# A change to a kernel

A Trainium2 kernel in Tile for eight cores. Each change is traced through the code before it is run; then its result is given, and at the end why.

## The inputs

From the reference program:

~~~python
kernel_name = 'mk_perceiver_d1_seqx_r4_c825d0'
~~~

The reference program's inputs, by name, type and shape, before any split over the cores:

~~~text
x: bfloat16 [32, 32, 1024]
ctx_4096: bfloat16 [32, 257, 1024]
L0_xattn_Wq: bfloat16 [1024, 1024]
L0_xattn_Wk: bfloat16 [1024, 256]
L0_xattn_Wv: bfloat16 [1024, 256]
L0_xattn_Wo: bfloat16 [1024, 1024]
L0_attn_eta: bfloat16 [1]
L0_ffn_gate_w: bfloat16 [1024, 8]
L0_ffn_expert_w: bfloat16 [8, 1024, 1024]
~~~

## The kernel

This version passes the check below.

~~~python
from contextlib import ExitStack
import numpy as np
import ml_dtypes
import concourse.bass as bass
from concourse import mybir
FP = mybir.dt.float32
BF = mybir.dt.bfloat16
ALU = mybir.AluOpType
ACT = mybir.ActivationFunctionType
AX = mybir.AxisListType
GROUPS = [list(range(8))]
SCALE = 32 ** -0.5
EPS = 1e-5
WARM = 22
def input_shard_spec():
    core = ("core_a", "core_b", "hbm")
    return {"x": (core, None, None), "ctx_4096": (core, None, None)}
def kernel(tc, ins, outs):
    nc = tc.nc
    x, ctx = ins["x"], ins["ctx_4096"]
    wq, wk, wv, wo = (ins["L0_xattn_W" + c] for c in "qkvo")
    eta, gw, ew = ins["L0_attn_eta"], ins["L0_ffn_gate_w"], ins["L0_ffn_expert_w"]
    out = outs[0][:].rearrange("b s d -> (b s) d")
    x2d = x[:].rearrange("b s d -> (b s) d")
    bf = ml_dtypes.bfloat16
    ident_d = nc.inline_tensor(np.eye(128).astype(bf), name="ident_c")
    vm = np.zeros((128, 2, 8), np.float32)
    for p in range(128):
        for j in range(2):
            vm[p, j, 4 * j + p // 32] = 1
    vm_d = nc.inline_tensor(vm.reshape(128, 16).astype(bf), name="vm_c")
    dm = np.full((128, 128), 1e30, np.float32)
    for b in range(4):
        dm[b * 32:b * 32 + 32, b * 32:b * 32 + 32] = 0
    dm_d = nc.inline_tensor(dm.astype(bf), name="dm_c")
    slot_d = nc.inline_tensor(np.tile(np.arange(128) - 128.0, (128, 1)).astype(bf), name="slot_c")
    upper_d = nc.inline_tensor(np.triu(np.ones((128, 128)), 1).astype(bf), name="upper_c")
    iota_d = nc.inline_tensor(np.tile(np.arange(8, dtype=np.float32), (128, 1)), name="iota_c")
    ctx_stack = ExitStack()
    E = mybir.EngineType
    with ctx_stack:
        def pool(name, bufs=1, side="left"):
            return ctx_stack.enter_context(tc.sbuf_pool(name=name, bufs=bufs, side=side))
        cp = pool("const")
        mp = pool("mid")
        def pair(p, shape, dt, name):
            return [p.tile(shape, dt, name=f"{name}{h}") for h in range(2)]
        attn_stack = ExitStack()
        ep = attn_stack.enter_context(tc.sbuf_pool(name="early", bufs=1, side="right"))
        wp = attn_stack.enter_context(tc.sbuf_pool(name="work", bufs=2, side="right"))
        front_stack = ExitStack()
        fp = front_stack.enter_context(tc.sbuf_pool(name="front", bufs=1, side="left"))
        ps_stack = ExitStack()
        pp = ps_stack.enter_context(tc.psum_pool(name="ps", bufs=1))
        xs = mp.tile([128, 1024], BF, name="xs")
        ident = cp.tile([128, 128], BF, name="ident")
        cl = ep.tile([4, 1024], BF, name="cl", tag="cl")
        vmask = cp.tile([128, 2, 8], BF, name="vmask")
        dmt = cp.tile([128, 128], BF, name="dmt")
        iota = cp.tile([128, 8], FP, name="iota")
        slot = cp.tile([128, 128], BF, name="slot")
        upper = cp.tile([128, 128], BF, name="upper")
        ones = cp.tile([128, 128], BF, name="ones")
        nc.vector.memset(ones[:], 1.0)
        gws = cp.tile([128, 8, 9], BF, name="gws")
        nc.vector.memset(gws[:, :, 8], 1.0 / 1024)
        etab = cp.tile([128, 1], BF, name="etab")
        epst = cp.tile([128, 1], FP, name="epst")
        wos = mp.tile([128, 8, 1024], BF, name="wos")
        wes = [mp.tile([128, 8, 8, 256], BF, name=f"we{c}") for c in range(2)]
        ewv = ew[:].rearrange("e (kt p) n -> p e kt n", p=128)
        wkv = fp.tile([128, 2, 8, 256], BF, name="wkv")
        wqs = fp.tile([128, 8, 1024], BF, name="wqs")
        cT = [fp.tile([128, 8, 256], BF, name=f"cT{b}") for b in range(4)]
        wqv = wq[:].rearrange("(kt p) n -> p kt n", p=128)
        nc.scalar.dma_start(out=wkv[:, 0], in_=wk[:].rearrange("(kt p) n -> p kt n", p=128))
        nc.scalar.dma_start(out=wkv[:, 1], in_=wv[:].rearrange("(kt p) n -> p kt n", p=128))
        nc.gpsimd.dma_start(out=ident[:], in_=ident_d[:])
        nc.gpsimd.dma_start(out=xs[:], in_=x2d[:, :])
        nc.gpsimd.dma_start(out=cl[:], in_=ctx[:, 256, :])
        nc.gpsimd.dma_start(out=vmask[:], in_=vm_d[:].rearrange("p (j g) -> p j g", j=2))
        nc.scalar.preload_act_table_set("natural_log_exp_and_others")
        for b in range(4):
            nc.sync.dma_start_transpose(out=cT[b][:], in_=ctx[b, 0:256, :])
            if b == 1:
                for j in range(2):
                    nc.sync.dma_start(out=wqs[:, :, j * 512:(j + 1) * 512], in_=wqv[:, :, j * 512:(j + 1) * 512])
        nc.sync.dma_start(out=dmt[:], in_=dm_d[:])
        nc.sync.dma_start(out=iota[:], in_=iota_d[:])
        nc.sync.dma_start(out=slot[:], in_=slot_d[:])
        nc.sync.dma_start(out=upper[:], in_=upper_d[:])
        nc.sync.dma_start(out=gws[:, :, 0:8], in_=gw[:].rearrange("(kt p) e -> p kt e", p=128))
        nc.sync.dma_start(out=etab[:], in_=eta[:].unsqueeze(0).to_broadcast([128, 1]))
        wov = wo[:].rearrange("(j gg r d) n -> gg d j r n", j=2, gg=4, r=4, d=32)
        for gg in range(4):
            for j in range(2):
                nc.sync.dma_start(out=wos[gg * 32:gg * 32 + 32, j * 4:j * 4 + 4, :], in_=wov[gg, :, j])
        def load_we(c):
            for e in range(8):
                nc.sync.dma_start(out=wes[c][:, e], in_=ewv[:, e, :, c * 256:(c + 1) * 256])
        load_we(0)
        load_we(1)
        etaf = cp.tile([128, 1], FP, name="etaf")
        nc.gpsimd.tensor_copy(out=etaf[:], in_=etab[:])
        nc.vector.memset(epst[:], EPS)
        zero = ep.tile([128, 256], BF, name="zero")
        nc.vector.memset(zero[:], 0.0)
        bd = ep.tile([128, 256], BF, name="bd")
        nc.vector.memset(bd[:], 0.0)
        pl = [ep.tile([128, 128], BF, name=f"pl{b}") for b in range(4)]
        for b in range(4):
            nc.vector.memset(pl[b][:], 0.0)
        x1 = None
        aT = mp.tile([128, 2, 4, 4, 32], BF, name="aT")
        kT = ep.tile([128, 2, 4, 264], BF, name="kT", tag="kT")
        vS = ep.tile([128, 4, 2, 256], BF, name="vS")
        qT = ep.tile([128, 2, 4, 4, 128], BF, name="qT")
        nc.gpsimd.memset(qT[:], 0.0)
        qs = ep.tile([128, 2, 4, 4, 32], BF, name="qs", tag="qs")
        clT = ep.tile([128, 8, 4], BF, name="clT")
        xn = pair(ep, [128, 512], BF, "xn")
        xnT = pair(ep, [128, 4, 128], BF, "xnT")
        sums = ep.tile([128, 4, 8], FP, name="sums")
        def layernorm(sp, src, dst, tag):
            st = sp.tile([128, 2, 6], FP, name=f"st{tag}")
            for i in range(2):
                nc.vector.bn_stats(out=st[:, i, :], in_=src[i])
            mv = sp.tile([128, 2], FP, name=f"mv{tag}")
            nc.vector.bn_aggr(out=mv[:], in_=st[:])
            lnv = sp.tile([128, 1], FP, name=f"lnv{tag}")
            nc.scalar.activation(out=lnv[:], in_=mv[:, 1:2], func=ACT.Ln, bias=epst[:], scale=1.0)
            rs = sp.tile([128, 1], FP, name=f"rs{tag}")
            nc.scalar.activation(out=rs[:], in_=lnv[:], func=ACT.Exp, scale=-0.5)
            nb = sp.tile([128, 1], FP, name=f"nb{tag}")
            nc.vector.tensor_scalar(out=nb[:], in0=mv[:, 0:1], scalar1=rs[:], scalar2=-1.0,
                                    op0=ALU.mult, op1=ALU.mult)
            nc.vector.tensor_scalar(out=dst[0], in0=src[0], scalar1=mv[:, 0:1], scalar2=rs[:],
                                    op0=ALU.subtract, op1=ALU.mult)
            nc.scalar.activation(out=dst[1], in_=src[1], func=ACT.Identity, bias=nb[:], scale=rs[:])
            return mv, rs, lnv
        def transpose8(pts, dst, src):
            for h in range(2):
                for k in range(4):
                    nc.tensor.transpose(pts[h][:, k, :], src[h][:, k * 128:(k + 1) * 128], ident[:])
                if h:
                    nc.scalar.copy(out=dst[h][:], in_=pts[h][:])
                else:
                    nc.vector.tensor_copy(out=dst[h][:], in_=pts[h][:])
        def acc(shape, dt, name):
            return pp.tile(shape, dt, name=name, tag="acc", bufs=3)
        def kproj(b, j):
            kp = acc([128, 256], FP, "kp")
            for k in range(8):
                nc.tensor.matmul(kp[:], lhsT=wkv[:, 0, k, j * 128:(j + 1) * 128],
                                 rhs=cT[b][:, k, :], start=k == 0, stop=k == 7)
            nc.scalar.copy(out=kT[:, j, b, 0:256], in_=kp[:])
        def vproj(b, c):
            vp = acc([128, 256], FP, "vp")
            for k in range(8):
                nc.tensor.matmul(vp[:], lhsT=cT[b][:, k, c * 128:(c + 1) * 128],
                                 rhs=wkv[:, 1, k, :], start=k == 0, stop=k == 7)
            if c:
                nc.scalar.copy(out=vS[:, b, c], in_=vp[:])
            else:
                nc.vector.tensor_copy(out=vS[:, b, c], in_=vp[:])
        def kv_pieces(b):
            return [lambda i=i: (kproj if i < 2 else vproj)(b, i % 2) for i in range(4)]
        vz = ep.tile([128, 2, 4, 8], BF, name="vz")
        def leftover_a():
            lp = acc([128, 8, 4], BF, "lp")
            for k in range(8):
                nc.tensor.transpose(lp[:, k, :], cl[:, k * 128:(k + 1) * 128], ident[0:4, 0:4])
            nc.vector.tensor_copy(out=clT[:], in_=lp[:])
        def leftover_b():
            kl = acc([128, 2, 4], FP, "kl")
            for j in range(2):
                for k in range(8):
                    nc.tensor.matmul(kl[:, j, :], lhsT=wkv[:, 0, k, j * 128:(j + 1) * 128],
                                     rhs=clT[:, k, :], start=k == 0, stop=k == 7)
            nc.vector.tensor_copy(out=kT[:, :, :, 256], in_=kl[:])
            vl = acc([128, 2, 4], FP, "vl")
            for j in range(2):
                for k in range(8):
                    nc.tensor.matmul(vl[:, j, :], lhsT=wkv[:, 1, k, j * 128:(j + 1) * 128],
                                     rhs=clT[:, k, :], start=k == 0, stop=k == 7)
            for j in range(2):
                nc.vector.tensor_tensor(out=vz[:, j], in0=vl[:, j, :].unsqueeze(2).to_broadcast([128, 4, 8]),
                                        in1=vmask[:, j, :].unsqueeze(1).to_broadcast([128, 4, 8]), op=ALU.mult)
        def leftover_c():
            bp = acc([32, 2, 128], BF, "bp")
            for j in range(2):
                nc.tensor.transpose(bp[:, j, :], vz[:, j].rearrange("p b g -> p (b g)"), ident[:])
            nc.vector.tensor_copy(out=bd[0:32, :], in_=bp[:].rearrange("p j n -> p (j n)"))
        def qproj(j):
            qp = acc([128, 4, 4, 32], FP, "qp")
            for k in range(8):
                nc.tensor.matmul(qp[:], lhsT=xnT[k // 4][:, k % 4, :], rhs=wqs[:, k, j * 512:(j + 1) * 512],
                                 start=k == 0, stop=k == 7)
            nc.scalar.activation(out=qs[:, j], in_=qp[:].rearrange("p gg r d -> p r gg d"),
                                 func=ACT.Copy, scale=SCALE)
        def qtrans(j):
            qt = acc([128, 4, 4, 32], BF, "qt")
            for r in range(4):
                nc.tensor.transpose(qt[:, r].rearrange("p b q -> p (b q)"),
                                    qs[:, j, r].rearrange("p g d -> p (g d)"), ident[:])
            for gg in range(4):
                rows = slice(gg * 32, gg * 32 + 32)
                dst = qT[rows, j, gg].rearrange("p b (r q) -> p b r q", r=4)
                src = qt[rows].rearrange("p r b q -> p b r q")
                if gg % 2:
                    nc.vector.tensor_copy(out=dst, in_=src)
                else:
                    nc.scalar.copy(out=dst, in_=src)
        pbs, obs, sts, ptss = {}, {}, {}, {}
        def score(b, g):
            h, i = g // 2, g % 2
            if i == 0:
                pbs[b, h] = wp.tile([128, 2, 264], BF, name="pb", bufs=4)
            j, gg = g // 4, g % 4
            s = pp.tile([128, 512], FP, name="s", bufs=4)
            nc.tensor.matmul(s[:, 0:257], lhsT=qT[:, j, gg, b], rhs=kT[:, j, b, 0:257], start=True, stop=True)
            nm = wp.tile([128, 1], FP, name="nm", bufs=4)
            nc.vector.tensor_reduce(out=nm[:], in_=s[:, 0:257], axis=AX.X, op=ALU.max, negate=True)
            nc.scalar.activation(out=pbs[b, h][:, i, 0:257], in_=s[:, 0:257], func=ACT.Exp,
                                 bias=nm[:], scale=1.0, accum_out=sums[:, b, g:g + 1])
        def ptrans(b, h):
            last = h == 3
            pb = pbs[b, h]
            nc.gpsimd.tensor_copy(out=pl[b][:, b * 8 + 2 * h:b * 8 + 2 * h + 2], in_=pb[:, :, 256])
            pt = acc([128, 5, 128], BF, "ptp")
            for i in range(2):
                for c in range(2):
                    nc.tensor.transpose(pt[:, i * 2 + c, :], pb[:, i, c * 128:(c + 1) * 128], ident[:])
            if last:
                nc.tensor.transpose(pt[:, 4, :], pl[b][:], ident[:])
            n = 5 if last else 4
            pts = ptss[b, h] = wp.tile([128, 5, 128], BF, name="pts", bufs=3)
            nc.vector.tensor_copy(out=pts[:, 0:n], in_=pt[:, 0:n])
        def pv(b, h):
            if h == 0:
                obs[b] = pp.tile([128, 8, 32], FP, name="ob")
                nc.tensor.matmul(obs[b][:], lhsT=zero[:, 0:128], rhs=zero[:], start=True, stop=False,
                                 skip_group_check=True)
            pts, ob = ptss[b, h], obs[b]
            if h == 3:
                nc.tensor.matmul(ob[:], lhsT=pts[:, 4, :], rhs=bd[:], start=False, stop=False, skip_group_check=True)
            for i in range(2):
                g = 2 * h + i
                for c in range(2):
                    nc.tensor.matmul(ob[:, g, :], lhsT=pts[:, i * 2 + c, :], rhs=vS[:, b, c, g * 32:(g + 1) * 32],
                                     start=False, stop=h == 3 and i == 1 and c == 1, skip_group_check=True)
        ons = {}
        def normalise(b):
            rs = wp.tile([128, 8], FP, name="rsum")
            nc.vector.reciprocal(out=rs[:], in_=sums[:, b, :])
            on = ons[b] = wp.tile([128, 8, 32], BF, name="on")
            nc.vector.tensor_tensor(out=on[:], in0=obs[b][:], in1=rs[:].unsqueeze(2).to_broadcast([128, 8, 32]),
                                    op=ALU.mult)
        def otrans(b):
            ot = acc([128, 2, 128], BF, "ot")
            for j in range(2):
                nc.tensor.transpose(ot[:, j, :], ons[b][:, j * 4:j * 4 + 4, :].rearrange("p g d -> p (g d)"), ident[:])
            nc.vector.tensor_copy(out=aT[:, :, :, b, :], in_=ot[:].rearrange("p j (r q) -> p j r q", r=4))
        kv0, kv1, kv2, kv3 = (kv_pieces(b) for b in range(4))
        gs_ = [(b, g) for b in range(4) for g in range(8)]
        with tc.manual_schedule(engines={E.PE, E.DVE, E.Activation}):
            warm = acc([128, 256], FP, "warm")
            for i in range(WARM):
                nc.tensor.matmul(warm[:], lhsT=zero[:, 0:128], rhs=zero[:], start=True, stop=True)
            for piece in kv0:
                piece()
            layernorm(ep, [xs[:, 0:512], xs[:, 512:1024]], [t[:] for t in xn], "a")
            leftover_a()
            kv1[0]()
            leftover_b()
            kv1[1]()
            leftover_c()
            transpose8([acc([128, 4, 128], BF, "pt") for _ in range(2)], xnT, xn)
            qproj(0)
            kv1[2]()
            qtrans(0)
            qproj(1)
            for i in range(3):
                score(*gs_[i])
            kv1[3]()
            qtrans(1)
            fill = [None, kv2[0], None, kv2[1], kv2[2], kv2[3], None, kv3[0], kv3[1], None, kv3[2], kv3[3]]
            steps = [(b, h) for b in range(4) for h in range(4)]
            for i, (b, h) in enumerate(steps):
                if 2 * i + 3 < 32:
                    score(*gs_[2 * i + 3])
                if i < len(fill) and fill[i]:
                    fill[i]()
                if 2 * i + 4 < 32:
                    score(*gs_[2 * i + 4])
                if i == len(fill):
                    front_stack.close()
                    wes.append(pool("late2").tile([128, 8, 8, 256], BF, name="we2"))
                    load_we(2)
                ptrans(b, h)
                if i > 0:
                    pv(*steps[i - 1])
                    if h == 0:
                        normalise(b - 1)
                    if h == 1 and b > 0:
                        otrans(b - 1)
            pv(3, 3)
            normalise(3)
            otrans(3)
        ps_stack.close()
        attn_stack.close()
        wes.append(pool("late3", side="right").tile([128, 8, 8, 256], BF, name="we3"))
        load_we(3)
        late = pool("late")
        with tc.psum_pool(name="ps2", bufs=1) as pp:
            def fin(shape, dt, name):
                return late.tile(shape, dt, name=name)
            def work(shape, dt, name):
                return pp.tile(shape, dt, name=name, tag="w", bufs=4)
            r1 = pair(pp, [128, 512], FP, "r1")
            for h in range(2):
                nc.tensor.matmul(r1[h][:], lhsT=ident[:], rhs=xs[:, h * 512:(h + 1) * 512], start=True, stop=False)
            for h in range(2):
                for k in range(8):
                    nc.tensor.matmul(r1[h][:], lhsT=aT[:, k // 4, k % 4].rearrange("p b q -> p (b q)"),
                                     rhs=wos[:, k, h * 512:(h + 1) * 512], start=False, stop=k == 7)
            z2 = pair(late, [128, 512], BF, "z2")
            mv2, rs2, lnv2 = layernorm(late, [t[:] for t in r1], [t[:] for t in z2], "b")
            std2 = fin([128, 1], FP, "std2")
            nc.scalar.activation(out=std2[:], in_=lnv2[:], func=ACT.Exp, scale=0.5)
            zT = pair(late, [128, 4, 128], BF, "zT")
            transpose8([work([128, 4, 128], BF, "pt") for _ in range(2)], zT, z2)
            lg = pp.tile([128, 128], FP, name="lg", tag="sm")
            nc.tensor.matmul(lg[:], lhsT=ident[:], rhs=dmt[:], start=True, stop=False)
            for k in range(8):
                nc.tensor.matmul(lg[:], lhsT=zT[k // 4][:, k % 4, :], rhs=zT[k // 4][:, k % 4, :],
                                 start=False, stop=k == 7)
            uc = work([128, 2, 9], FP, "uc")
            for k in range(8):
                nc.tensor.matmul(uc[:, 0, :], lhsT=zT[k // 4][:, k % 4, :], rhs=gws[:, k, :], start=k == 0, stop=k == 7)
            for k in range(8):
                nc.tensor.matmul(uc[:, 1, :], lhsT=ones[:], rhs=gws[:, k, :], start=k == 0, stop=k == 7)
            for h in range(2):
                nc.tensor.matmul(r1[h][:], lhsT=ident[:], rhs=z2[h][:], start=False, stop=False, skip_group_check=True)
            mn = fin([128, 1], FP, "mn")
            nc.vector.tensor_reduce(out=mn[:], in_=lg[:], axis=AX.X, op=ALU.min)
            pz = fin([128, 128], BF, "pz")
            psm = fin([128, 1], FP, "psm")
            nc.scalar.activation(out=pz[:], in_=lg[:], func=ACT.Exp, bias=mn[:], scale=-1.0, accum_out=psm[:])
            ub = fin([128, 9], BF, "ub")
            nc.vector.tensor_copy(out=ub[:], in_=uc[:, 0, :])
            cneg = fin([128, 9], FP, "cneg")
            nc.vector.tensor_scalar(out=cneg[:], in0=uc[:, 1, :], scalar1=-1.0, scalar2=None, op0=ALU.mult)
            rsz = fin([128, 1], FP, "rsz")
            nc.vector.reciprocal(out=rsz[:], in_=psm[:])
            pe = fin([128, 128], BF, "pe")
            nc.vector.tensor_scalar(out=pe[:], in0=pz[:], scalar1=rsz[:], scalar2=etaf[:], op0=ALU.mult, op1=ALU.mult)
            ptz = pp.tile([128, 128], BF, name="ptz", tag="sm")
            nc.tensor.transpose(ptz[:], pe[:], ident[:])
            peT = fin([128, 128], BF, "peT")
            nc.vector.tensor_copy(out=peT[:], in_=ptz[:])
            us = fin([128, 9], FP, "us")
            nc.vector.scalar_tensor_tensor(out=us[:], in0=uc[:, 0, :], scalar=std2[:], in1=ub[:],
                                           op0=ALU.mult, op1=ALU.add)
            gt = fin([128, 9], FP, "gt")
            nc.vector.scalar_tensor_tensor(out=gt[:], in0=cneg[:], scalar=mv2[:, 0:1], in1=us[:],
                                           op0=ALU.mult, op1=ALU.subtract)
            gp = pp.tile([128, 9], FP, name="gp", tag="sm")
            nc.tensor.matmul(gp[:], lhsT=peT[:], rhs=ub[:], start=True, stop=True)
            for h in range(2):
                nc.tensor.matmul(r1[h][:], lhsT=peT[:], rhs=z2[h][:], start=False, stop=True, skip_group_check=True)
            gg9 = fin([128, 9], FP, "gg9")
            nc.vector.tensor_tensor(out=gg9[:], in0=gp[:], in1=gt[:], op=ALU.subtract)
            m3 = gg9[:, 8:9]
            nm3 = fin([128, 1], FP, "nm3")
            nc.vector.tensor_scalar(out=nm3[:], in0=m3, scalar1=-1.0, scalar2=None, op0=ALU.mult)
            ss = fin([128, 2], FP, "ss")
            junk = fin([128, 512], BF, "junk")
            for h in range(2):
                nc.scalar.activation(out=junk[:], in_=r1[h][:], func=ACT.Square, bias=nm3[:], scale=1.0,
                                     accum_out=ss[:, h:h + 1])
            lo8 = fin([128, 8], FP, "lo8")
            nc.vector.scalar_tensor_tensor(out=lo8[:], in0=cneg[:, 0:8], scalar=m3, in1=gg9[:, 0:8],
                                           op0=ALU.mult, op1=ALU.add)
            m8 = fin([128, 8], FP, "m8")
            nc.vector.max(out=m8[:], in_=lo8[:])
            i8 = fin([128, 8], mybir.dt.uint32, "i8")
            nc.vector.max_index(out=i8[:], in_max=m8[:], in_values=lo8[:])
            i8f = fin([128, 8], FP, "i8f")
            nc.vector.tensor_copy(out=i8f[:], in_=i8[:])
            oh = fin([128, 8], FP, "oh")
            nc.vector.tensor_scalar(out=oh[:], in0=iota[:], scalar1=i8f[:, 0:1], scalar2=None, op0=ALU.is_equal)
            sel = fin([128, 8], BF, "sel")
            nc.vector.scalar_tensor_tensor(out=sel[:], in0=iota[:], scalar=i8f[:, 1:2], in1=oh[:],
                                           op0=ALU.is_equal, op1=ALU.add)
            pos = pp.tile([128, 16], FP, name="pos", tag="sm")
            nc.tensor.matmul(pos[:, 0:8], lhsT=upper[:], rhs=sel[:], start=True, stop=True)
            nc.tensor.matmul(pos[:, 8:16], lhsT=ones[:], rhs=sel[:], start=True, stop=True)
            posx = fin([128, 8], BF, "posx")
            nc.vector.scalar_tensor_tensor(out=posx[:], in0=sel[:], scalar=-128.0, in1=pos[:, 0:8],
                                           op0=ALU.mult, op1=ALU.add)
            rs3 = fin([128, 1], FP, "rs3")
            v3 = fin([128, 1], FP, "v3")
            nc.vector.tensor_tensor(out=v3[:], in0=ss[:, 0:1], in1=ss[:, 1:2], op=ALU.add)
            nc.scalar.activation(out=v3[:], in_=v3[:], func=ACT.Ln, bias=epst[:], scale=1.0 / 1024)
            nc.scalar.activation(out=rs3[:], in_=v3[:], func=ACT.Exp, scale=-0.5)
            nb3 = fin([128, 1], FP, "nb3")
            nc.vector.tensor_tensor(out=nb3[:], in0=nm3[:], in1=rs3[:], op=ALU.mult)
            z3 = pair(late, [128, 512], BF, "z3")
            nc.vector.tensor_scalar(out=z3[0][:], in0=r1[0][:], scalar1=m3, scalar2=rs3[:],
                                    op0=ALU.subtract, op1=ALU.mult)
            nc.scalar.activation(out=z3[1][:], in_=r1[1][:], func=ACT.Identity, bias=nb3[:], scale=rs3[:])
            def places(base, tag):
                dd = fin([128, 8, 64], BF, "dd" + tag)
                nc.vector.tensor_tensor(out=dd[:], in0=slot[:, base:base + 64].unsqueeze(1).to_broadcast([128, 8, 64]),
                                        in1=posx[:].unsqueeze(2).to_broadcast([128, 8, 64]), op=ALU.is_equal)
                return dd
            dd = places(0, "a")
            longest = fin([128, 1], mybir.dt.int32, "longest")
            nc.vector.tensor_reduce(out=longest[:], in_=pos[:, 8:16], axis=AX.X, op=ALU.max)
            df = fin([128, 1], FP, "df")
            nc.gpsimd.tensor_tensor(out=df[:], in0=m8[:, 1:2], in1=m8[:, 0:1], op=ALU.subtract)
            ex = fin([128, 1], FP, "ex")
            nc.scalar.activation(out=ex[:], in_=df[:], func=ACT.Exp, scale=rs3[:])
            w12 = fin([128, 2], FP, "w12")
            dn = fin([128, 1], FP, "dn")
            nc.vector.tensor_scalar(out=dn[:], in0=ex[:], scalar1=1.0, scalar2=None, op0=ALU.add)
            nc.vector.reciprocal(out=w12[:, 0:1], in_=dn[:])
            nc.vector.tensor_tensor(out=w12[:, 1:2], in0=ex[:], in1=w12[:, 0:1], op=ALU.mult)
            we = fin([128, 8], FP, "we")
            oh2 = fin([128, 8], FP, "oh2")
            nc.vector.tensor_scalar(out=we[:], in0=oh[:], scalar1=w12[:, 0:1], scalar2=None, op0=ALU.mult)
            nc.vector.tensor_scalar(out=oh2[:], in0=iota[:], scalar1=i8f[:, 1:2], scalar2=w12[:, 1:2],
                                    op0=ALU.is_equal, op1=ALU.mult)
            nc.vector.tensor_tensor(out=we[:], in0=we[:], in1=oh2[:], op=ALU.add)
            def gather(dd, tag):
                zg = []
                for k in range(8):
                    zp = work([128, 512], FP, "zp" + tag)
                    nc.tensor.matmul(zp[:], lhsT=z3[k // 4][:, (k % 4) * 128:(k % 4) * 128 + 128],
                                     rhs=dd[:].rearrange("p e s -> p (e s)"), start=True, stop=True)
                    zg.append(late.tile([128, 512], BF, name=f"zg{tag}{k}", tag=f"zg{k}"))
                    if k % 2:
                        nc.scalar.copy(out=zg[k][:], in_=zp[:])
                    else:
                        nc.vector.tensor_copy(out=zg[k][:], in_=zp[:])
                dw = fin([128, 8, 64], BF, "dw" + tag)
                nc.gpsimd.tensor_tensor(out=dw[:], in0=dd[:], in1=we[:].unsqueeze(2).to_broadcast([128, 8, 64]),
                                        op=ALU.mult)
                return zg, dw
            def flip(dw, tag):
                dp = work([128, 4, 128], BF, "dp" + tag)
                for p in range(4):
                    nc.tensor.transpose(dp[:, p, :], dw[:, 2 * p:2 * p + 2, :].rearrange("p e s -> p (e s)"), ident[:])
                dwT = fin([128, 4, 128], BF, "dwT" + tag)
                nc.vector.tensor_copy(out=dwT[:], in_=dp[:])
                return dwT
            def experts(zg, p, w, n, tag):
                y = work([128, 512], FP, "y" + tag)
                for k in range(8):
                    for e in range(2):
                        c0 = (2 * p + e) * 64
                        nc.tensor.matmul(y[e * 64:e * 64 + 64, 0:n], lhsT=zg[k][:, c0:c0 + 64], rhs=w(e, k),
                                         start=k == 0, stop=k == 7)
                yb = late.tile([128, 512], BF, name="yb" + tag, tag="yb", bufs=3)
                if p % 2:
                    nc.scalar.copy(out=yb[:, 0:n], in_=y[:, 0:n])
                else:
                    nc.vector.tensor_copy(out=yb[:, 0:n], in_=y[:, 0:n])
                return yb
            def combine(yb, dwT, p, lo, n):
                h = lo // 512
                nc.tensor.matmul(r1[h][:, lo - h * 512:lo - h * 512 + n], lhsT=dwT[:, p, :], rhs=yb[:, 0:n],
                                 start=False, stop=False, skip_group_check=True)
            def chunk(c, dwT, tag="a"):
                pend = None
                for p in range(4):
                    yb = experts(zg, p, lambda e, k: wes[c][:, 2 * p + e, k, :], 256, tag)
                    if pend:
                        combine(*pend)
                    pend = (yb, dwT, p, c * 256, 256)
                combine(*pend)
            def send(c):
                lo = c * 256
                h = lo // 512
                ob = fin([128, 256], BF, f"ob{c}")
                nc.vector.tensor_copy(out=ob[:], in_=r1[h][:, lo - h * 512:lo - h * 512 + 256])
                ev = late.tile([128, 8, 256], BF, name=f"ev{c}", tag="ev", bufs=2)
                with tc.collective(replica_groups=GROUPS, shared_outs=[ev[:]], sems=1) as cc:
                    (recv,) = cc.sems
                    cc.remote_dma_broadcast_einops(ev[:], ob[:], remote_sem=recv, repeat="R p f -> S p R f")
                    cc.wait_inc(recv, 16, acquire=[ev[:]])
                nc.sync.dma_start(out=out[:, lo:lo + 256].rearrange("(r p) f -> p r f", p=128), in_=ev[:])
            n_max = nc.values_load(longest[0:1, 0:1], engines=(E.PE, E.DVE, E.Activation, E.Pool), min_val=0, max_val=128)
            with tc.If(n_max > 64):
                zg, dw = gather(places(64, "b"), "b")
                dwT = flip(dw, "b")
                for p in range(4):
                    for h in range(2):
                        w2 = late.tile([128, 2, 8, 512], BF, name="w2")
                        nc.gpsimd.dma_start(out=w2[:, 0], in_=ewv[:, 2 * p, :, h * 512:h * 512 + 512])
                        nc.gpsimd.dma_start(out=w2[:, 1], in_=ewv[:, 2 * p + 1, :, h * 512:h * 512 + 512])
                        combine(experts(zg, p, lambda e, k: w2[:, e, k, :], 512, "b"), dwT, p, h * 512, 512)
            zg, dw = gather(dd, "a")
            dwT = flip(dw, "a")
            for c in range(4):
                chunk(c, dwT)
                send(c)
~~~

## The check

Each version is built for the chip and then run in the instruction-level simulator with its race detector on. The run must end, and the outputs must be finite and agree with the reference within bounds. A version can fail by a data race, a semaphore race, a deadlock, NaN or inf, wrong values, a read of memory that it has not written, or a refusal by the build. The simulator fills memory that was never written with NaN and refuses most reads of bytes that still belong to an earlier tile. Tile gives a tile its slot at its first write; tiles of one tag take their slots in the order in which the code first writes them, while other ready work may be reordered; a deadlock over slots is found when the kernel is built.

## Change 1, to the kernel above

~~~diff
--- before.py
+++ after.py
@@ -317,6 +317,12 @@
                 return late.tile(shape, dt, name=name)
             def work(shape, dt, name):
                 return pp.tile(shape, dt, name=name, tag="w", bufs=4)
+            order = tc.manual_schedule(engines={E.PE, E.DVE, E.Activation})
+            ctx_stack.enter_context(order)
+            def keep_busy(n):
+                idle = work([128, 512], FP, "idle")
+                for i in range(n):
+                    nc.tensor.matmul(idle[:], lhsT=ident[:], rhs=xs[:, 0:512], start=True, stop=True)
             r1 = pair(pp, [128, 512], FP, "r1")
             for h in range(2):
                 nc.tensor.matmul(r1[h][:], lhsT=ident[:], rhs=xs[:, h * 512:(h + 1) * 512], start=True, stop=False)
@@ -369,6 +375,7 @@
             nc.tensor.matmul(gp[:], lhsT=peT[:], rhs=ub[:], start=True, stop=True)
             for h in range(2):
                 nc.tensor.matmul(r1[h][:], lhsT=peT[:], rhs=z2[h][:], start=False, stop=True, skip_group_check=True)
+            keep_busy(3)
             gg9 = fin([128, 9], FP, "gg9")
             nc.vector.tensor_tensor(out=gg9[:], in0=gp[:], in1=gt[:], op=ALU.subtract)
             m3 = gg9[:, 8:9]
@@ -403,13 +410,6 @@
             v3 = fin([128, 1], FP, "v3")
             nc.vector.tensor_tensor(out=v3[:], in0=ss[:, 0:1], in1=ss[:, 1:2], op=ALU.add)
             nc.scalar.activation(out=v3[:], in_=v3[:], func=ACT.Ln, bias=epst[:], scale=1.0 / 1024)
-            nc.scalar.activation(out=rs3[:], in_=v3[:], func=ACT.Exp, scale=-0.5)
-            nb3 = fin([128, 1], FP, "nb3")
-            nc.vector.tensor_tensor(out=nb3[:], in0=nm3[:], in1=rs3[:], op=ALU.mult)
-            z3 = pair(late, [128, 512], BF, "z3")
-            nc.vector.tensor_scalar(out=z3[0][:], in0=r1[0][:], scalar1=m3, scalar2=rs3[:],
-                                    op0=ALU.subtract, op1=ALU.mult)
-            nc.scalar.activation(out=z3[1][:], in_=r1[1][:], func=ACT.Identity, bias=nb3[:], scale=rs3[:])
             def places(base, tag):
                 dd = fin([128, 8, 64], BF, "dd" + tag)
                 nc.vector.tensor_tensor(out=dd[:], in0=slot[:, base:base + 64].unsqueeze(1).to_broadcast([128, 8, 64]),
@@ -418,6 +418,14 @@
             dd = places(0, "a")
             longest = fin([128, 1], mybir.dt.int32, "longest")
             nc.vector.tensor_reduce(out=longest[:], in_=pos[:, 8:16], axis=AX.X, op=ALU.max)
+            keep_busy(6)
+            nc.scalar.activation(out=rs3[:], in_=v3[:], func=ACT.Exp, scale=-0.5)
+            nb3 = fin([128, 1], FP, "nb3")
+            nc.vector.tensor_tensor(out=nb3[:], in0=nm3[:], in1=rs3[:], op=ALU.mult)
+            z3 = pair(late, [128, 512], BF, "z3")
+            nc.vector.tensor_scalar(out=z3[0][:], in0=r1[0][:], scalar1=m3, scalar2=rs3[:],
+                                    op0=ALU.subtract, op1=ALU.mult)
+            nc.scalar.activation(out=z3[1][:], in_=r1[1][:], func=ACT.Identity, bias=nb3[:], scale=rs3[:])
             df = fin([128, 1], FP, "df")
             nc.gpsimd.tensor_tensor(out=df[:], in0=m8[:, 1:2], in1=m8[:, 0:1], op=ALU.subtract)
             ex = fin([128, 1], FP, "ex")
@@ -439,13 +447,14 @@
                     zp = work([128, 512], FP, "zp" + tag)
                     nc.tensor.matmul(zp[:], lhsT=z3[k // 4][:, (k % 4) * 128:(k % 4) * 128 + 128],
                                      rhs=dd[:].rearrange("p e s -> p (e s)"), start=True, stop=True)
-                    zg.append(late.tile([128, 512], BF, name=f"zg{tag}{k}", tag=f"zg{k}"))
-                    if k % 2:
+                    zg.append(late.tile([128, 512], BF, name=f"zg{tag}{k}"))
+                    if k % 2 and tag == "a":
                         nc.scalar.copy(out=zg[k][:], in_=zp[:])
                     else:
                         nc.vector.tensor_copy(out=zg[k][:], in_=zp[:])
                 dw = fin([128, 8, 64], BF, "dw" + tag)
-                nc.gpsimd.tensor_tensor(out=dw[:], in0=dd[:], in1=we[:].unsqueeze(2).to_broadcast([128, 8, 64]),
+                eng = nc.gpsimd if tag == "a" else nc.vector
+                eng.tensor_tensor(out=dw[:], in0=dd[:], in1=we[:].unsqueeze(2).to_broadcast([128, 8, 64]),
                                         op=ALU.mult)
                 return zg, dw
             def flip(dw, tag):
@@ -462,8 +471,8 @@
                         c0 = (2 * p + e) * 64
                         nc.tensor.matmul(y[e * 64:e * 64 + 64, 0:n], lhsT=zg[k][:, c0:c0 + 64], rhs=w(e, k),
                                          start=k == 0, stop=k == 7)
-                yb = late.tile([128, 512], BF, name="yb" + tag, tag="yb", bufs=3)
-                if p % 2:
+                yb = late.tile([128, 256], BF, name="yb" + tag, bufs=3 if tag == "a" else 1)
+                if p % 2 and tag == "a":
                     nc.scalar.copy(out=yb[:, 0:n], in_=y[:, 0:n])
                 else:
                     nc.vector.tensor_copy(out=yb[:, 0:n], in_=y[:, 0:n])
@@ -472,14 +481,6 @@
                 h = lo // 512
                 nc.tensor.matmul(r1[h][:, lo - h * 512:lo - h * 512 + n], lhsT=dwT[:, p, :], rhs=yb[:, 0:n],
                                  start=False, stop=False, skip_group_check=True)
-            def chunk(c, dwT, tag="a"):
-                pend = None
-                for p in range(4):
-                    yb = experts(zg, p, lambda e, k: wes[c][:, 2 * p + e, k, :], 256, tag)
-                    if pend:
-                        combine(*pend)
-                    pend = (yb, dwT, p, c * 256, 256)
-                combine(*pend)
             def send(c):
                 lo = c * 256
                 h = lo // 512
@@ -491,18 +492,27 @@
                     cc.remote_dma_broadcast_einops(ev[:], ob[:], remote_sem=recv, repeat="R p f -> S p R f")
                     cc.wait_inc(recv, 16, acquire=[ev[:]])
                 nc.sync.dma_start(out=out[:, lo:lo + 256].rearrange("(r p) f -> p r f", p=128), in_=ev[:])
-            n_max = nc.values_load(longest[0:1, 0:1], engines=(E.PE, E.DVE, E.Activation, E.Pool), min_val=0, max_val=128)
-            with tc.If(n_max > 64):
-                zg, dw = gather(places(64, "b"), "b")
-                dwT = flip(dw, "b")
+            n_max = nc.values_load(longest[0:1, 0:1], engines=(E.PE, E.DVE, E.Pool), min_val=0, max_val=128)
+            zg, dw = gather(dd, "a")
+            todo = None
+            for c in range(4):
                 for p in range(4):
-                    for h in range(2):
-                        w2 = late.tile([128, 2, 8, 512], BF, name="w2")
-                        nc.gpsimd.dma_start(out=w2[:, 0], in_=ewv[:, 2 * p, :, h * 512:h * 512 + 512])
-                        nc.gpsimd.dma_start(out=w2[:, 1], in_=ewv[:, 2 * p + 1, :, h * 512:h * 512 + 512])
-                        combine(experts(zg, p, lambda e, k: w2[:, e, k, :], 512, "b"), dwT, p, h * 512, 512)
-            zg, dw = gather(dd, "a")
-            dwT = flip(dw, "a")
-            for c in range(4):
-                chunk(c, dwT)
-                send(c)
+                    yb = experts(zg, p, lambda e, k: wes[c][:, 2 * p + e, k, :], 256, "a")
+                    if not todo:
+                        dwT = flip(dw, "a")
+                    else:
+                        combine(*todo)
+                    todo = (yb, dwT, p, c * 256, 256)
+                    if p == 0 and c == 1:
+                        with tc.If(n_max > 64):
+                            zgb, dwb = gather(places(64, "b"), "b")
+                            dwTb = flip(dwb, "b")
+                            for q in range(4):
+                                for lo in range(0, 1024, 256):
+                                    w2 = late.tile([128, 2, 8, 256], BF, name="w2")
+                                    nc.gpsimd.dma_start(out=w2[:], in_=ewv[:, 2 * q:2 * q + 2, :, lo:lo + 256])
+                                    combine(experts(zgb, q, lambda e, k: w2[:, e, k, :], 256, "b"), dwTb, q, lo, 256)
+                    if p == 0 and c:
+                        send(c - 1)
+            combine(*todo)
+            send(3)
~~~

### Trace

1. The diff, hunk by hunk.
   - (a) A second `tc.manual_schedule` over PE, DVE and Activation is entered on `ctx_stack`. `keep_busy` writes a tag-`w` PSUM tile.
   - (b) `keep_busy(3)` follows the `peT` matmuls.
   - (c, d) The `rs3`, `nb3` and `z3` block moves below `places(0, "a")` and `longest`, after `keep_busy(6)`.
   - (e) `gather`: `zg` loses the tag that both variants shared, and the "b" variant uses DVE only, its `dw` included.
   - (f) `yb` becomes `[128, 256]`, with 3 buffers for "a" and 1 for "b".
   - (g) `chunk` is removed.
   - (h) `values_load` drops Activation. One flat loop holds experts, combines, the `If` at c=1, p=0, and the sends. `w2` is halved.

2. Scope of (a): is the nesting legal? `order` is entered after `late`, so `ctx_stack` closes it before `late`. The `ps2` pool was opened before `order` and closes while `order` is still open. `front_stack.close()` has the same shape: a pool opened before the first schedule closes inside it. How the builder treats `tc.If` inside a manual schedule is not printed, so nothing is concluded from it.

3. `keep_busy` operands: `ident[:]` is bf16 [128,128], and `xs[:, 0:512]` is bf16 with 512 columns. The output is 512 fp32 = 2048 bytes, one bank. Both sources were written long before. Each matmul has `start=True`, and the Trainium skill's PSUM page says that clears bits only in the bank × quadrants written. Live tiles do not share that bank, so `r1` keeps its bits. Banks: `r1` 2 + `w` 4 + `sm` 1 = 7 of 8.

4. Can slots of `w` deadlock under fixed order? First writes run pt, pt, uc, idle, idle, zp0..zp7, y, dp, y and so on.
   - The first idle takes the fourth slot. The second needs a slot from pt, whose readers are the two `dst` copies, both earlier in DVE and ACT order.
   - `uc` is last read by `us` on DVE, which needs `std2` (ACT, issued earlier).
   - zp4 needs a slot from zp0..zp3, freed for example by zp0's DVE copy. That copy follows `we`, which needs `ex` on ACT, which needs `rs3` and, from Pool, `df`; none of these needs a later PE instruction.
   - No chain points back to a later PE instruction.

5. Tag `sm`, one slot: lg, ptz, gp, pos. `ptz` waits for `mn` (DVE) and `pz` (ACT), and `pe` depends on both anyway. `gp` waits for the `peT` copy. `pos` waits for `gg9`, which `sel` already depends on. `pos` is read by `posx` and `longest`, both on DVE and already issued. Fixed order agrees with the data flow.

6. The moved block: does anything read `rs3` or `z3` before they are written? `places(0, "a")` reads `slot` and `posx`; `longest` reads `pos`. The first readers of `rs3` are `nb3`, `z3` and `ex`, all below. On ACT the order is Ln into `v3`, Exp into `rs3`, Identity into `z3[1]`, then `ex`. `keep_busy` touches none of these, so every read has its producer above it.

7. Engines of the `If`: `values_load` now covers PE, DVE and Pool.
   - `places` is DVE.
   - `gather(..., "b")` copies with `if k % 2 and tag == "a"` false, so DVE; its `eng` is `nc.vector`.
   - `flip` uses PE and DVE.
   - `experts` tests `p % 2 and tag == "a"`, so DVE.
   - `combine` is PE; the `w2` load is on `nc.gpsimd`.
   No Activation instruction remains inside, matching the shorter list. DVE may read PSUM, and Pool touches none there.

8. The loop by hand.
   - c=0, p=0: experts produce yb(0,0); `todo` is None, so `flip(dw, "a")` runs. No send.
   - c=0, p=1: experts, then `combine` of (0,0).
   - c=1, p=0: experts (1,0), `combine` of (0,3), `todo`=(1,0). The `If` runs, then `send(0)`.
   - c=2, p=1: experts, `combine` of (2,0).
   - c=3, p=0: `combine` of (2,3), `send(2)`.
   - c=3, p=3: `combine` of (3,2); after the loop `combine(*todo)` adds (3,3), then `send(3)`.
   Every column block has its four pairs before its copy.

9. Do overflow contributions reach chunk 0? The `If` covers q=0..3 and `lo` 0, 256, 512, 768, adding to `r1` with `start=False`. It stands before `send(0)`, so the DVE copy `ob` in `send(0)` follows it through the `r1` dependency. All four sends include it.

10. Lifetimes across the `If`. `zg` "a" is still needed for c=1..3, and names `zga{k}` and `zgb{k}` keep them apart; a shared tag with one buffer would have blocked here. Pending yb(1,0) sits in `yba`, while the branch uses `ybb`. `dwT` and `dwTb` differ, as do `dd` and `ddb`. With `ybb` at one buffer the sequence is y matmuls, DVE copy, combine, then next y; the copy waits on an earlier combine. `w2` with one buffer likewise waits on earlier matmuls.

11. Slots of `w` on entering the `If`: earlier y tiles of odd p were read by ACT, which has issued those copies already and takes no branch. A PE wait on them inside the branch is always satisfied. Both branch outcomes must agree on later semaphore state; Tile owns those waits.

12. Shapes of `w2`: the tile is [128,2,8,256] and the source is `ewv[:, 2*q:2*q+2, :, lo:lo+256]`. The kt stride is 128·1024 elements, and 8 of them equal the e stride 1048576, so e and kt run as one dimension of 16. That is 2048 rows of 512 bytes, 128 per engine. `w2[:, e, k, :]` gives 256 columns, matching `y[..., 0:256]` and `yb[:, 0:n]`.

13. SBUF change per partition: `zg` 8 → 16 KiB, `yb` 3 → 2 KiB, `w2` 16 → 8 KiB. Net is minus 1 KiB.

14. Bank conflict: `send(0)` has DVE reading `r1[0]` columns 0:256 while the next PE `combine` writes columns 256:512 of that bank. Hardware would raise a collision if both overlapped. Tile's same-bank tracking within one tensor serialises the two engines, so no unordered pair is left.

15. Collectives: the order stays `send(0)`..`send(3)` on every core, all after the `If`. A core that takes the branch merely arrives late. `ev` with two buffers waits for the earlier output DMA. The engine of `cc.wait_inc` is not printed.

16. Weighing: no fault is certain on the printed lines. The riskiest new access is the branch's `combine` into `r1` between the chunks; `send(c - 1)` placed after the `If`, plus the separate `zgb`/`ybb`/`dwTb` names, closes it. The remaining doubt is the builder's handling of a branch and collectives under a manual schedule. The forecast is a pass.

Verdict before the run: it passes the check (chance of passing: 82 in 100).

### Result

The version passed the check.

## Why change 1 passed

A near version deadlocked:

~~~text
concourse.bass_interp.DeadlockException: Deadlock detected!
Tile ybb_1343 (needed by I-1280, BassTileConditionalBlock from kernel.py::507) is waiting for a slot of tag 'yb' of pool 'late' (bufs=3); only 1 of that tag's slots is held (by yba_1277), but this control-flow block can't start until as many are free as its body uses.
If the tiles on a line above must be live at the same time, raise bufs= for their tag or give some of them another tag.
Core 0, ins I-1677, InstTensorCopy from kernel.py::488 deadlocked waiting for instruction I-1609, InstMatmult from kernel.py::482 to complete in instruction I-1677
[cut]
~~~

From that version to this one:

~~~diff
--- before.py
+++ after.py
@@ -472,5 +472,5 @@
                         nc.tensor.matmul(y[e * 64:e * 64 + 64, 0:n], lhsT=zg[k][:, c0:c0 + 64], rhs=w(e, k),
                                          start=k == 0, stop=k == 7)
-                yb = late.tile([128, 512], BF, name="yb" + tag, tag="yb", bufs=3)
+                yb = late.tile([128, 256], BF, name="yb" + tag, bufs=3 if tag == "a" else 1)
                 if p % 2 and tag == "a":
                     nc.scalar.copy(out=yb[:, 0:n], in_=y[:, 0:n])
~~~

The fragile place is the one yb tile that stays live across the branch. At c=1, p=0 `todo = (yb, dwT, p, c * 256, 256)` holds the result of experts for (1,0), and its `combine(*todo)` comes only after the `If`, at p=1.

The near version gave both variants `tag="yb", bufs=3`. Its message states the rule: the `BassTileConditionalBlock` "can't start until as many are free as its body uses". The body makes 16 yb tiles in turn, so it likely asks for all three slots, while `yba_1277`, likely the (1,0) tile, holds one. Its reader is behind the block and PE's order is fixed, so each waits for the other.

Here the tag defaults to the name, and `bufs=3 if tag == "a" else 1` gives `ybb` its own slot, which nothing outside the branch holds. `zga{k}`/`zgb{k}` are separated the same way. The four `w` slots are shared, but every earlier `w` tile, the (1,0) y included, has its last reader before the `If`.

The starting kernel also had `tag="yb"`. It was safe there because its `If` stood before every chunk, so no yb tile was live across it.

On a chip. No chip run of this version is shown, and a pass in the simulator leaves that open.

The trace in hindsight. Step 10 decided it: "Pending yb(1,0) sits in `yba`, while the branch uses `ybb`". It lacked the rule in the message, that the block can't start until as many slots of tag `yb` are free as its body uses, so it did not see that even three shared buffers deadlock. The pass settles the doubts of steps 2 and 16: the builder accepts a branch and collectives under this manual schedule. Step 15 left open the engine of `cc.wait_inc`; by default it holds none, and later accesses to `ev` wait.

To carry over. When a conditional block moves between a tile's write and its last read under a fixed order, check for every tag the block uses whether a tile made outside still holds a slot; by the message, the block starts only when as many slots are free as its body uses.
